# A change to a kernel

A Trainium2 kernel in raw Bass. Each change is traced through the code before it is run; then its result is given, and at the end why.

## The inputs

From the reference program:

~~~python
kernel_name = 'mk_decoder_preln_d2_seqx_r8_7937d3'
~~~

The reference program's inputs, by name, type and shape:

~~~text
x: float32 [4, 512, 128]
ctx_1024: float32 [4, 77, 128]
mask_BxSxS2_ik0: int32 [4, 512, 77]
L0_attn_Wq: float32 [128, 128]
L0_attn_bq: float32 [128]
L0_attn_Wk: float32 [128, 128]
L0_attn_bk: float32 [128]
L0_attn_Wv: float32 [128, 128]
L0_attn_bv: float32 [128]
L0_attn_Wo: float32 [128, 128]
L0_attn_bo: float32 [128]
L0_xattn_wq: float32 [128, 128]
L0_xattn_bq: float32 [128]
L0_xattn_wk: float32 [128, 128]
L0_xattn_bk: float32 [128]
L0_xattn_wv: float32 [128, 128]
L0_xattn_bv: float32 [128]
L0_xattn_wo: float32 [128, 128]
L0_xattn_bo: float32 [128]
L0_ffn_sw1: float32 [128, 256]
L0_ffn_sw2: float32 [128, 256]
L0_ffn_sw3: float32 [256, 128]
L0_ffn_ew1: float32 [8, 128, 256]
L0_ffn_ew2: float32 [8, 128, 256]
L0_ffn_ew3: float32 [8, 256, 128]
L0_ffn_rw: float32 [128, 8]
L0_ffn_rb: float32 [8]
L1_attn_Wq: float32 [128, 128]
L1_attn_Wk: float32 [128, 128]
L1_attn_Wv: float32 [128, 128]
L1_xattn_Wq: float32 [128, 128]
L1_xattn_Wk: float32 [128, 128]
L1_xattn_Wv: float32 [128, 128]
L1_xattn_gru_wi: float32 [384, 128]
L1_xattn_gru_wh: float32 [384, 128]
L1_xattn_gru_bi: float32 [384]
L1_xattn_gru_bh: float32 [384]
L1_xattn_slot_norm_w: float32 [128]
L1_xattn_input_norm_w: float32 [128]
L1_ffn_w_fc: float32 [512, 128]
L1_ffn_b_fc: float32 [512]
L1_ffn_w_proj: float32 [128, 512]
L1_ffn_b_proj: float32 [128]
~~~

## The kernel

This version passes the check below. Parts that the changes do not touch are left out, as marked.

~~~python
import math
from contextlib import ExitStack
import numpy as np
import concourse.bass as bass
from concourse import mybir
F32, F16, BF16 = mybir.dt.float32, mybir.dt.float16, mybir.dt.bfloat16
I32, U32 = mybir.dt.int32, mybir.dt.uint32
ALU, ACT, AX = mybir.AluOpType, mybir.ActivationFunctionType, mybir.AxisListType
P = 128
B, S, D = 4, 512, 128
T = S // P
C = 77
H, DH = 16, 8
GH = 4
NG = H // GH
EXPERTS, HID = 9, 256
ROUNDS = 3
FC = 512
BLK = 32
SCALE = 1.0 / math.sqrt(DH)
MASKED = -60000.0
LN_EPS, RMS_EPS = 1e-5, 1e-6
M_ROW, J_ROW, ROWS = 24, 25, 28
W_ALIBI, W_CROSS, W_LATE, W_ROUTE = 0, 512, 1024, 1408
W_UP = W_ROUTE + 8
W_COLS = W_UP + EXPERTS * 2 * HID
V_BQ0, V_BK0, V_BQ1, V_BK1, V_SLOT, V_INPUT, V_BI, V_BH, V_COLS = 0, 1, 2, 3, 4, 5, 6, 9, 12
R_BV0, R_BO0, R_BV1, R_BO1, R_FC, R_PROJ, R_RB, R_COLS = 0, 128, 256, 384, 512, 1024, 1152, 1160
K_ID, K_QH, K_QL, K_KH, K_KL, K_MASK, K_MASKT, K_COLS = 0, 128, 640, 1152, 1664, 2176, 2432, 2560
E_Q, E_K, E_V, E_WI, E_WH, E_COLS = 0, 128, 256, 384, 768, 1152
KINDS = ("alibi", "cross", "late")
PHASES = ("alibi", "cross", "moe", "late", "slots", "quant")
PREP = {"alibi": 4, "cross": 2, "late": 4, "moe": 2, "slots": 2, "quant": 2}
SLOT_CTX_USES = 3
MAX_UNITS = {"alibi": 12, "cross": 4, "late": 16}
POST = {"alibi": 2, "cross": 2, "late": 0}
CTX_USES = 3
EXP_UNITS = {"alibi": 6, "cross": 2, "late": 8}
PROB_SLOTS = {"alibi": 6, "cross": 4, "late": 8}
GROUPS = B * NG
CREDIT = 2
PV_CREDIT = 8
SET_UP = 11
LN_STEPS = 13
MOE_ADDS = 1 + T * (EXPERTS - 1)
def plan():
    base, ring, pair, group, high, adds, stages = {}, 0, 0, 0, 0, 0, 0
    for n, ph in enumerate(PHASES):
# ... lines 49 to 57 left out
        if ph in KINDS:
# ... lines 59 to 79 left out
def max_units(kind):
    if kind == "late":
        return [(g, t, 1, S) for t in range(T) for g in range(GH)]
    if kind == "cross":
        return [(g, 0, T, C) for g in range(GH)]
    return [(g, t, n, w) for t, n, w in ((3, 1, S), (2, 1, 3 * P), (0, 2, 2 * P)) for g in range(GH)]
def key_stages(kind):
    if kind == "late":
        return [[(k, 0, 0)] for k in range(T)]
    if kind == "cross":
        return [[(0, 0, 0)]]
    return [[(0, 0, 0)], [(1, P, 0), (3, 3 * P, 3 * P)], [(2, 2 * P, 0)]]
def stage_width(stage):
    return max(col + S - q0 for _, q0, col in stage)
MAX_CHUNK = {"alibi": (3, 3, 3, 3), "cross": (1, 1, 1, 1), "late": (4, 4, 4, 4)}
EXP_CHUNK = {"alibi": (2, 1, 2, 1), "cross": (1, 1, 0, 0), "late": (2, 2, 2, 2)}
def chunk(units, sizes, j):
    a = sum(sizes[:j])
    return list(enumerate(units))[a:a + sizes[j]]
def stages_of(kind, j):
    a = sum(EXP_CHUNK[kind][:j])
    z = a + EXP_CHUNK[kind][j]
    return range(a // 2, z // 2)
def max_use(kind, base, n, u):
    late = u < sum(MAX_CHUNK[kind][:2])
    return base + n * MAX_UNITS[kind] + u + max(0, n - 1 - late)
def out_use(kind, base, n):
    units = min((n + 2) * MAX_UNITS[kind] + sum(MAX_CHUNK[kind][:2]), GROUPS * MAX_UNITS[kind])
    return base + units + n
def at(use, kind, base, b, i, *a):
    if isinstance(b, int):
        return use(kind, base, b * NG + i, *a)
    return use(kind, base, NG + i, *a) + (b - 1) * NG * (MAX_UNITS[kind] + 1)
def bank_of(use, kind, base, b, i, *a):
    return use(kind, base, (b if isinstance(b, int) else 1) * NG + i, *a) % 2
def decoder(nc, w_split, w_down, w_slots, w_quant, vecs, rows, x_in, ctx_in, pen_in, penT_in,
            k16, k32, kj, out, phases=PHASES):
    base = plan()
    with ExitStack() as ctx:
        def sb(name, shape, dt=F32):
            return ctx.enter_context(nc.sbuf_tensor(name, shape, dt))
        def sem(name):
            return ctx.enter_context(nc.semaphore(name))
        sel_bank = ctx.enter_context(nc.psum_tensor("sel_bank", [P, 512], F32))
        sum_bank = ctx.enter_context(nc.psum_tensor("sum_bank", [P, 512], F32))
        ring_bank = ctx.enter_context(nc.psum_tensor("ring_bank", [P, 2, 512], F32))
        pair_bank = ctx.enter_context(nc.psum_tensor("pair_bank", [P, 2, 2, 512], F32))
# ... lines 127 to 133 left out
        stage = sb("stage", [P, W_COLS])
# ... lines 135 to 141 left out
        c16 = sb("c16", [P, K_COLS], F16)
        id32 = sb("id32", [P, P])
        seen = sb("seen", [P, P])
        qconst = sb("qconst", [P, NG + 1])
        krow = sb("krow", [1, P + S], F16)
        ones_row = sb("ones_row", [1, P])
        ones_col = sb("ones_col", [P, 1])
        zero_vec = sb("zero_vec", [P, 1])
        Qh, Ql = sb("Qh", [P, B, S], F16), sb("Ql", [P, B, S], F16)
        Kh, Kl = sb("Kh", [P, B, S], F16), sb("Kl", [P, B, S], F16)
        V = sb("V", [P, B, T, D])
        Vone, Vzero = (sb(n, [P, 2, T, GH, DH + 1]) for n in ("Vone", "Vzero"))
        only_sum = sb("only_sum", [P, DH + 1])
        sums = sb("sums", [P, S])
        Qr, Kf, Qf = sb("Qr", [P, NG, S], F16), sb("Kf", [P, NG, S], F16), sb("Qf", [P, NG, S], F16)
        Mneg = sb("Mneg", [P, 2, T, P], F16)
        probs = sb("probs", [P, 10, 2 * S])
        diag = sb("diag", [P, 8, 2, P])
        half = sb("half", [P, T])
        rden = sb("rden", [P, 2, T, GH])
        O = sb("O", [P, B, T, D])
        OTh, OTl = sb("OTh", [P, S], F16), sb("OTl", [P, S], F16)
        cx = sb("cx", [C, B, D])
        cTh, cTl = sb("cTh", [P, B * C], F16), sb("cTl", [P, B * C], F16)
        peni = diag[:].bitcast(I32).rearrange("p a b c -> p (a b c)")[:, 0:B * T * C]\
            .rearrange("p (b t c) -> p b t c", b=B, t=T)
        pen = sb("pen", [P, B, T, C], F16)
        penT = sb("penT", [C, B, S], F16)
        penTi = probs[0:C, 0:2, :].bitcast(I32).rearrange("p a (b c) -> p (a b) c", b=2)
        logit, top8 = sb("logit", [P, T, 8]), sb("top8", [P, T, 8])
# ... lines 172 to 176 left out
        hT, work, expo, reset, update = (room[:, i] for i in range(5))
# ... lines 178 to 182 left out
        nmax, esum, erec = sb("nmax", [C, B]), sb("esum", [C, B]), sb("erec", [C, B])
        brz = sb("brz", [P, 2])
        eps_vec = sb("eps_vec", [P, 1])
        gel = [probs[:, i] for i in range(2)]
        rounded = probs[:, 2]
        halves = probs[:, 3:10].rearrange("p a b -> p (a b)").bitcast(BF16)
        xq, xqT, wfcT, wprojT, wq16 = (halves[:, i * S:(i + 1) * S] for i in range(5))
        gq = [halves[:, (5 + 2 * i) * S:(7 + 2 * i) * S] for i in range(2)]
        gqT = [halves[:, (9 + 2 * i) * S:(11 + 2 * i) * S] for i in range(2)]
        identb = halves[:, 13 * S:13 * S + P]
        amax, magic = sb("amax", [P, 32]), sb("magic", [P, 32])
        names = """x_in c_in m_in out_done ready_split ready_pen ln_step a_ready a_free high
            s_ready s_free qsel_ready qr_done ksel_ready kf_done mt_ready qfin_done pv_done sums_taken v_staged
            rec_done diag_ready x_added post_sum gate_step gate_sub gate_exp gate_done silu_done
            down_ready moe_added var_done rstd_done set_up
            ctx_sq ctx_std ctx_rec ctx_norm slot_w e_h e_sq e_ms e_std e_rs e_rt e_sn e_q e_qs
            e_s e_nm e_exp e_r e_v e_ur e_t e_u e_rz e_gr e_gz e_n e_a e_c e_tn e_d e_e
            q_step wq_done wt_ready wt_done xq_done xt_ready xt_done g_taken q_ready""".split()
        sm = {n: sem(n) for n in names}
        loaded = [sem(f"loaded{i}") for i in range(7)]
        def slot_bank(b):
            return pair_bank[:, b // 2, b % 2]
        def side_bank(b):
            return ring_bank[:, b] if b < 2 else (sel_bank[:] if b == 2 else sum_bank[:])
        def wait_x(eng, ph, b):
            if ph == "moe":
                eng.wait_ge(sm["moe_added"], 1 + MOE_ADDS * (b + 1))
            elif ph == "slots":
                eng.wait_ge(sm["a_free"], CREDIT + base[ph]["ring"] + SLOT_CTX_USES + B + b + 1)
            elif POST.get(ph):
                eng.wait_ge(sm["a_free"], CREDIT + base[ph]["post"] + b * POST[ph] + 2)
            else:
                eng.wait_ge(sm["x_added"], base[ph]["adds"] + b + 1)
# ... lines 216 to 220 left out
        def _(sp):
            for b in range(B):
                sp.dma_start(x[:, b], x_in[:, b]).then_inc(sm["x_in"], 16)
            sp.dma_start(stage[:, 0:W_CROSS], w_split[:, 0:W_CROSS]).then_inc(loaded[0], 16)
            for dst, src in ((c16, k16), (id32, k32[:, 0:P]), (seen, k32[:, P:2 * P]), (qconst, k32[:, 2 * P:]), (krow, kj),
                             (vec, vecs), (row, rows)):
                sp.dma_start(dst[:], src).then_inc(sm["c_in"], 16)
            sp.dma_start(stage[:, W_CROSS:W_LATE], w_split[:, W_CROSS:W_LATE]).then_inc(loaded[1], 16)
            for dst, src in ((cx[:], ctx_in), (peni, pen_in), (penTi, penT_in)):
                sp.dma_start(dst, src).then_inc(sm["m_in"], 16)
            sp.dma_start(stage[:, W_LATE:W_ROUTE], w_split[:, W_LATE:W_ROUTE]).then_inc(loaded[2], 16)
            sp.dma_start(stage[:, W_ROUTE:W_COLS], w_split[:, W_ROUTE:W_COLS]).then_inc(loaded[3], 16)
            sp.dma_start(w3[:], w_down).then_inc(loaded[4], 16)
            sp.dma_start(we[:], w_slots).then_inc(loaded[5], 16)
# ... lines 235 to 241 left out
        def _(pool):
            nc.gpsimd.memset(half[:], -0.5).then_inc(sm["set_up"], 1)
            pool.wait_ge(sm["set_up"], 1)
            def split(i):
                a, z = ((0, W_CROSS), (W_CROSS, W_LATE), (W_LATE, W_ROUTE), (W_ROUTE, W_COLS))[i]
                pool.wait_ge(loaded[i], 16)
                nc.gpsimd.tensor_copy(wh[:, a:z], stage[:, a:z]).then_inc(sm["set_up"], 1)
                pool.wait_ge(sm["set_up"], i + 2)
                nc.gpsimd.tensor_tensor(wl[:, a:z], stage[:, a:z], wh[:, a:z], ALU.subtract)\
                    .then_inc(sm["ready_split"], 1)
            def root_variances(ph):
                with pool.Fori(0, B) as b:
                    pool.wait_ge(sm["var_done"], base[ph]["ln"] + b + 1)
                    nc.gpsimd.tensor_tensor(rstd[:], rstd[:], half[:], ALU.pow).then_inc(sm["rstd_done"], 1)
            def stage_values(ph):
                f, units = base[ph], EXP_UNITS[ph]
                m, tiles = (C, 1) if ph == "cross" else (P, T)
                pool.wait_ge(sm["a_free"], CREDIT + f["max"])
                with pool.Fori(0, B) as b:
                    for i in range(NG):
                        n = b * NG + i
                        pool.wait_ge(sm["pv_done"], PV_CREDIT + f["pv"] + (n - 1) * (units // 2))
                        src = V[0:m, b, 0:tiles, i * GH * DH:(i + 1) * GH * DH]\
                            .rearrange("p t (g d) -> p t g d", g=GH)
                        nc.gpsimd.tensor_copy(Vone[0:m, i % 2, 0:tiles, :, 0:DH], src).then_inc(sm["v_staged"], 1)
                        if ph != "late":
                            continue
                        nc.gpsimd.tensor_copy(Vzero[:, i % 2, :, :, 0:DH], src).then_inc(sm["v_staged"], 1)
                        for u in range(units):
                            pool.wait_ge(sm["s_free"], CREDIT + f["pair"] + n * units + u + 1)
                            k = u // 2
                            nc.gpsimd.tensor_tensor(
                                diag[:, u], probs[:, u].rearrange("p (r c) -> p r c", r=2)[:, :, k * P:(k + 1) * P],
                                seen[:].unsqueeze(1).to_broadcast([P, 2, P]), ALU.mult)\
                                .then_inc(sm["diag_ready"], 1)
            pool.wait_ge(sm["c_in"], 112)
            split(0)
            for ph in mains:
                root_variances(ph)
                if ph == "alibi":
                    pool.wait_ge(sm["m_in"], 48)
                    nc.gpsimd.tensor_scalar(pen[:], peni, 0, MASKED, ALU.is_equal, ALU.mult)\
                        .then_inc(sm["ready_pen"], 1)
                    nc.gpsimd.tensor_scalar(penT[:], penTi, 0, MASKED, ALU.is_equal, ALU.mult)\
                        .then_inc(sm["ready_pen"], 1)
                    for i in range(1, 4):
                        split(i)
                if ph in KINDS:
                    stage_values(ph)
        @block.scalar
        def _(act):
            def high_half(dst, u, par, bias=0.0, width=S):
                act.wait_ge(sm["a_ready"], u + 1)
                nc.scalar.activation(dst, ring_bank[:, par, :width], ACT.Identity, bias=bias)\
                    .then_inc(sm["high"], 1)
            def attention(ph):
                f = base[ph]
                if ph == "alibi":
                    act.wait_ge(sm["c_in"], 112)
                if ph == "cross":
# ... lines 302 to 316 left out
                NE = EXP_UNITS[ph]
# ... lines 318 to 321 left out
                def take_q(b, i):
                    act.wait_ge(sm["qsel_ready"], f["group"] + b * NG + i + 1)
                    nc.scalar.activation(Qr[:, i], sel_bank[:], ACT.Identity, bias=qc(i)).then_inc(sm["qr_done"], 1)
                def exps(b, i, j):
                    n = b * NG + i
                    for u, _ in chunk(range(NE), EXP_CHUNK[ph], j):
                        slot = (i * NE + u) % PROB_SLOTS[ph]
                        act.wait_ge(sm["s_ready"], f["pair"] + n * NE + u + 1)
                        act.wait_ge(sm["pv_done"], PV_CREDIT + f["pv"] + (n - behind) * (NE // 2) + u // 2 + 1)
                        width = widths[u // 2]
                        pair = pair_bank[:parts, (f["pair"] + i * NE + u) % 2]
                        nc.scalar.activation(
                            probs[:parts, slot].rearrange("p (a b) -> p a b", a=2)[:, :, 0:width],
                            pair[:, :, 0:width], ACT.Exp, scale=SCALE).then_inc(sm["s_free"], 1)
                def take_sums(b, i):
                    act.wait_ge(sm["pv_done"], PV_CREDIT + f["pv"] + (b * NG + i + 1) * (NE // 2))
                    nc.scalar.activation(sums[:], sum_bank[:], ACT.Identity).then_inc(sm["sums_taken"], 1)
                def step(b, i, select, first=False):
                    for j in range(4):
                        exps(b, i, j)
                        if j == 0 and not first:
                            take_sums(b + (i - 1) // NG, (i - 1) % NG)
                        if j == 0 and select:
                            take_q(b + (i + 2) // NG, (i + 2) % NG)
# ... lines 346 to 360 left out
            def moe():
                f = base["moe"]
                with act.Fori(0, B) as b:
                    high_half(xTh[:], f["ring"] + b * PREP["moe"], f["ring"] % 2)
                    act.wait_ge(sm["gate_sub"], b + 1)
                    nc.scalar.activation(ex[:], shifted[:], ACT.Exp).then_inc(sm["gate_exp"], 1)
                    for n in range(2 * EXPERTS):
                        act.wait_ge(sm["s_ready"], f["pair"] + b * 2 * EXPERTS + n + 1)
                        nc.scalar.activation(silu[:, n % 2, :], pair_bank[:, (f["pair"] + n) % 2, 0],
                                             ACT.Silu).then_inc(sm["silu_done"], 1)
# ... lines 371 to 402 left out
            def quant():
                f = base["quant"]
                with act.Fori(0, B) as b:
                    act.wait_ge(sm["xt_ready"], b + 1)
                    nc.scalar.activation(xqT, sel_bank[:].bitcast(BF16)[:, 0:S], ACT.Identity)\
                        .then_inc(sm["xt_done"], 1)
                    for h in range(2):
                        use = b * 2 + h
                        act.wait_ge(sm["g_taken"], use + 1)
                        act.wait_ge(sm["s_ready"], f["pair"] + use + 1)
                        nc.scalar.activation(gel[h], pair_bank[:, (f["pair"] + h) % 2].rearrange("p a b -> p (a b)"),
                                             ACT.Gelu).then_inc(sm["s_free"], 1)
# ... lines 415 to 424 left out
        def _(dve):
            nc.vector.memset(ones_row[:], 1.0).then_inc(sm["post_sum"], 1)
            nc.vector.memset(ones_col[:], 1.0).then_inc(sm["post_sum"], 1)
            nc.vector.memset(zero_vec[:], 0.0).then_inc(sm["post_sum"], 1)
            nc.vector.memset(Vone[:], 1.0).then_inc(sm["post_sum"], 1)
            nc.vector.memset(Vzero[:], 0.0).then_inc(sm["post_sum"], 1)
            nc.vector.memset(only_sum[:, 0:DH], 0.0).then_inc(sm["post_sum"], 1)
            nc.vector.memset(only_sum[:, DH:DH + 1], 1.0).then_inc(sm["post_sum"], 1)
            nc.vector.memset(sum_bank[:], 0.0).then_inc(sm["post_sum"], 1)
            nc.vector.memset(Mneg[:], 0.0).then_inc(sm["post_sum"], 1)
# ... lines 435 to 438 left out
            dve.sem_inc(sm["s_free"], CREDIT)
            dve.sem_inc(sm["sums_taken"], 1)
# ... lines 441 to 444 left out
            def layer_norm(b, ph):
# ... lines 446 to 451 left out
                dve.wait_ge(sm["ln_step"], n + T)
                nc.vector.tensor_tensor(mean2[:], stats[:, :, 1], stats[:, :, 4], ALU.add).then_inc(sm["ln_step"], 1)
                nc.vector.tensor_tensor(apart[:], stats[:, :, 1], stats[:, :, 4], ALU.subtract)\
                    .then_inc(sm["ln_step"], 1)
# ... lines 456 to 458 left out
                dve.wait_ge(sm["ln_step"], n + T + 3)
                nc.vector.tensor_scalar(mean[:], mean2[:], 0.5, None, ALU.mult).then_inc(sm["ln_step"], 1)
                nc.vector.scalar_tensor_tensor(out=apart[:], in0=apart[:], scalar=0.25, in1=apart[:],
                                               op0=ALU.mult, op1=ALU.mult).then_inc(sm["ln_step"], 1)
                dve.wait_ge(sm["ln_step"], n + T + 5)
                nc.vector.scalar_tensor_tensor(out=rstd[:], in0=spread[:], scalar=1.0 / D, in1=apart[:],
                                               op0=ALU.mult, op1=ALU.add).then_inc(sm["var_done"], 1)
                dve.wait_ge(sm["rstd_done"], base[ph]["ln"] + b + 1)
                for t in range(T):
                    nc.vector.tensor_scalar(xn[:, t, :], x[:, b, t, :], mean[:, t:t + 1], rstd[:, t:t + 1],
                                            ALU.subtract, ALU.mult).then_inc(sm["ln_step"], 1)
            def low_half(dst, hi, par, h, bias=None, width=S):
                dve.wait_ge(sm["high"], h + 1)
                src = ring_bank[:, par, 0:width]
                if bias is None:
                    nc.vector.tensor_tensor(dst, src, hi, ALU.subtract).then_inc(sm["a_free"], 1)
                else:
                    nc.vector.scalar_tensor_tensor(out=dst, in0=src, scalar=vec[:, bias:bias + 1], in1=hi,
                                                   op0=ALU.add, op1=ALU.subtract).then_inc(sm["a_free"], 1)
            def attention(ph):
                f = base[ph]
                mu = max_units(ph)
                NM = len(mu)
# ... lines 482 to 495 left out
                NH = {"alibi": 3, "cross": 2, "late": 3}[ph]
# ... lines 497 to 500 left out
                    low_half(xTl[:], xTh[:], p0, f["high"] + b * NH)
                    low_half(Ql[:, b], Qh[:, b], 1 - p0, f["high"] + b * NH + 1, bias=bq)
                    if ph != "cross":
                        low_half(Kl[:, b], Kh[:, b], p0, f["high"] + b * NH + 2,
                                 bias=V_BK0 if ph == "alibi" else None)
                        dve.wait_ge(sm["a_ready"], f["ring"] + b * PREP[ph] + 4)
                        nc.vector.tensor_copy(
                            V[:, b], ring_bank[:, 1 - p0].rearrange("p (t d) -> p t d", t=T))\
                            .then_inc(sm["a_free"], 1)
                kw = C if ph == "cross" else S
                def take_k(b, i):
                    dve.wait_ge(sm["ksel_ready"], f["group"] + b * NG + i + 1)
                    nc.vector.tensor_scalar(Kf[:, i, 0:kw], sel_bank[:, 0:kw], qconst[:, NG:NG + 1], None, ALU.add)\
                        .then_inc(sm["kf_done"], 1)
                def maxima(b, i, j):
                    for u, (g, t, tiles, w) in chunk(mu, MAX_CHUNK[ph], j):
                        dve.wait_ge(sm["a_ready"], at(max_use, ph, f["max"], b, i, u) + 1)
                        src = ring_bank[:, bank_of(max_use, ph, f["max"], b, i, u), 0:tiles * w]
                        nc.vector.tensor_reduce(Mneg[:, i % 2, t:t + tiles, 32 * g + M_ROW],
                                                src.rearrange("p (t k) -> p t k", t=tiles), AX.X, ALU.max,
                                                negate=True).then_inc(sm["a_free"], 1)
                def finish_q(b, i):
                    dve.wait_ge(sm["mt_ready"], f["group"] + b * NG + i + 1)
                    nc.vector.tensor_tensor(Qf[:, i], sel_bank[:].bitcast(F16)[:, 0:S], Qr[:, i], ALU.add)\
                        .then_inc(sm["qfin_done"], 1)
                def normalise(b, i):
                    dve.wait_ge(sm["a_ready"], at(out_use, ph, f["max"], b, i) + 1)
                    src = ring_bank[:, bank_of(out_use, ph, f["max"], b, i)]\
                        .rearrange("p (t g r) -> p t g r", t=T, g=GH)
                    nc.vector.reciprocal(rden[:, i % 2], src[:, :, :, DH]).then_inc(sm["rec_done"], 1)
                    dve.wait_ge(sm["rec_done"], f["group"] + b * NG + i + 1)
                    w = GH * DH
                    nc.vector.tensor_tensor(
                        O[:, b, :, i * w:(i + 1) * w].rearrange("p t (g d) -> p t g d", g=GH), src[:, :, :, 0:DH],
                        rden[:, i % 2].unsqueeze(3).to_broadcast([P, T, GH, DH]), ALU.mult).then_inc(sm["a_free"], 1)
                def step(b, i, first=False, ahead=2):
                    b1, i1, b2, i2 = b + (i + 1) // NG, (i + 1) % NG, b + (i + 2) // NG, (i + 2) % NG
                    for j in range(4):
                        if j < 3 and ahead:
                            if j == 2 and ahead == 2:
                                take_k(b2, i2)
                            maxima(b1, i1, j + 1)
                        if j == 3 and ahead == 2:
                            maxima(b2, i2, 0)
                        if j == 0 and not first:
                            normalise(b + (i - 1) // NG, (i - 1) % NG)
                    if ahead:
                        finish_q(b1, i1)
# ... lines 549 to 569 left out
                else:
                    with dve.Fori(0, B) as b:
                        dve.wait_ge(sm["a_free"], CREDIT + f["post"])
                        nc.vector.tensor_tensor(x[:, b], O[:, b], x[:, b], ALU.add).then_inc(sm["x_added"], 1)
            def moe():
                f = base["moe"]
                p0 = f["ring"] % 2
                flat = lambda b: x[:, b].rearrange("p t d -> p (t d)")
                with dve.Fori(0, B) as b:
# ... lines 579 to 581 left out
                    nc.vector.tensor_copy(logit[:], ring_bank[:, 1 - p0, 0:T * 8].rearrange("p (t e) -> p t e", t=T))\
                        .then_inc(sm["a_free"], 1)
                    dve.wait_ge(sm["a_free"], CREDIT + f["ring"] + b * PREP["moe"] + 2)
                    nc.vector.tensor_copy(gsum[:], logit[:, :, 0]).then_inc(sm["gate_step"], 1)
                    for t in range(T):
# ... lines 587 to 594 left out
                    dve.wait_ge(sm["gate_step"], g0 + 5)
                    nc.vector.tensor_tensor(keep[:], ex[:], keep[:], ALU.mult).then_inc(sm["gate_step"], 1)
                    dve.wait_ge(sm["gate_step"], g0 + 6)
                    nc.vector.tensor_reduce(gsum[:], keep[:], AX.X, ALU.add).then_inc(sm["gate_step"], 1)
                    dve.wait_ge(sm["gate_step"], g0 + 7)
                    nc.vector.reciprocal(grec[:], gsum[:]).then_inc(sm["gate_step"], 1)
                    dve.wait_ge(sm["gate_step"], g0 + 8)
                    nc.vector.tensor_tensor(gate[:], keep[:], grec[:].unsqueeze(2).to_broadcast([P, T, 8]),
                                            ALU.mult).then_inc(sm["gate_done"], 1)
                    def add_expert(e):
                        dve.wait_ge(sm["down_ready"], b * EXPERTS + e + 1)
                        if e == 0:
                            nc.vector.tensor_tensor(flat(b), sum_bank[:], flat(b), ALU.add)\
                                .then_inc(sm["moe_added"], 1)
                            return
                        dve.wait_ge(sm["moe_added"], 1 + b * MOE_ADDS + 1 + T * (e - 1))
                        dve.wait_ge(sm["gate_done"], b + 1)
                        for t in range(T):
                            nc.vector.scalar_tensor_tensor(
                                out=x[:, b, t], in0=sum_bank[:, t * D:(t + 1) * D], scalar=gate[:, t, e - 1:e],
                                in1=x[:, b, t], op0=ALU.mult, op1=ALU.add).then_inc(sm["moe_added"], 1)
# ... lines 616 to 718 left out
            def quant():
# ... lines 720 to 723 left out
                for k, dst in enumerate((wfcT, wprojT)):
                    quantise(wq16, wqn[:, k], FC // BLK, k, "wq_done")
                    dve.wait_ge(sm["wt_ready"], k + 1)
                    nc.vector.tensor_copy(dst, sel_bank[:].bitcast(BF16)[:, 0:S]).then_inc(sm["wt_done"], 1)
                with dve.Fori(0, B) as b:
                    layer_norm(b, "quant")
                    dve.wait_ge(sm["ln_step"], (f["ln"] + b + 1) * LN_STEPS)
                    quantise(xq, xn[:].rearrange("p t d -> p (t d)"), S // BLK, 2 + b * 3, "xq_done")
                    for h in range(2):
                        dve.wait_ge(sm["s_free"], CREDIT + f["pair"] + b * 2 + h + 1)
                        quantise(gq[h], gel[h], 2 * FC // BLK, 3 + b * 3 + h, "g_taken")
                        dve.wait_ge(sm["a_ready"], f["ring"] + b * 2 + h + 1)
# ... lines 736 to 738 left out
                    nc.vector.tensor_tensor(x[:, b].rearrange("p t d -> p (t d)"), sum_bank[:],
                                            x[:, b].rearrange("p t d -> p (t d)"), ALU.add).then_inc(sm["x_added"], 1)
            for ph in mains:
                if ph in KINDS:
# ... lines 743 to 750 left out
        def _(pe):
            pe.sem_inc(sm["pv_done"], PV_CREDIT)
            pe.wait_ge(sm["post_sum"], SET_UP)
            pe.wait_ge(sm["c_in"], 112)
            def products(dst, pairs, done=None):
                for n, (lhsT, rhs) in enumerate(pairs):
                    last = nc.tensor.matmul(dst, lhsT, rhs, start=(n == 0), stop=(n == len(pairs) - 1))
                if done is not None:
                    last.then_inc(done, 1)
                return last
            def take_bank(u):
                pe.wait_ge(sm["a_free"], u + 1)
            def transpose_x(ph, b):
                f = base[ph]
                u = f["ring"] + b * PREP[ph]
                pe.wait_ge(sm["ln_step"], (f["ln"] + b + 1) * LN_STEPS)
                take_bank(u)
                for t in range(T):
                    last = nc.tensor.transpose(ring_bank[:, f["ring"] % 2, t * P:(t + 1) * P], xn[:, t, :], id32[:])
                last.then_inc(sm["a_ready"], 1)
                return u
            def split_pairs(w, lo, hi, n=D):
                return [(wh[:, w:w + n], hi), (wh[:, w:w + n], lo), (wl[:, w:w + n], hi)]
            def token_rows(dst, lo, hi, w, bias, n=D):
                pairs = [(hi, wh[:, w:w + n]), (lo, wh[:, w:w + n]), (hi, wl[:, w:w + n])]
                if bias is not None:
                    pairs.append((ones_row[0:1, 0:dst.shape[0]], row[0:1, bias:bias + n]))
                return products(dst, pairs)
            def attention(ph):
# ... lines 780 to 782 left out
                bo = {"alibi": R_BO0, "cross": R_BO1}.get(ph)
                pe.wait_ge(sm["ready_split"], w_ready[ph])
                if ph == "cross":
                    c0 = f["ctx"]
# ... lines 787 to 790 left out
                    last.then_inc(sm["a_ready"], 1)
                    pe.wait_ge(sm["a_free"], CREDIT + c0 + 1)
                    take_bank(c0 + 1)
                    products(ring_bank[:, (c0 + 1) % 2, 0:B * C], split_pairs(w0 + D, cTl[:], cTh[:]), sm["a_ready"])
# ... lines 795 to 800 left out
                with pe.Fori(0, B) as b:
                    u = transpose_x(ph, b)
                    pe.wait_ge(sm["a_free"], CREDIT + u + 1)
                    take_bank(u + 1)
                    products(ring_bank[:, 1 - p0], split_pairs(w0, xTl[:], xTh[:]), sm["a_ready"])
                    if ph != "cross":
                        take_bank(u + 2)
                        products(ring_bank[:, p0], split_pairs(w0 + D, xTl[:], xTh[:]), sm["a_ready"])
                        take_bank(u + 3)
                        for t in range(T):
                            last = token_rows(ring_bank[:, 1 - p0, t * D:(t + 1) * D], xTl[:, t * P:(t + 1) * P],
                                              xTh[:, t * P:(t + 1) * P], w0 + 2 * D, bv)
                        last.then_inc(sm["a_ready"], 1)
                mu, stages = max_units(ph), key_stages(ph)
                NE = EXP_UNITS[ph]
                rows_in_use = ROWS if ph == "alibi" else M_ROW + 1
                kw = C if ph == "cross" else S
                def select_q(b, i):
                    products(sel_bank[:], [(c16[:, K_QH + i * P:K_QH + (i + 1) * P], Qh[:, b]),
                                           (c16[:, K_QL + i * P:K_QL + (i + 1) * P], Ql[:, b])], sm["qsel_ready"])
                def select_k(b, i):
                    pe.wait_ge(sm["qr_done"], f["group"] + b * NG + i + 1)
                    pairs = [(c16[:, K_KH + i * P:K_KH + (i + 1) * P], Kh[:, b, 0:kw]),
                             (c16[:, K_KL + i * P:K_KL + (i + 1) * P], Kl[:, b, 0:kw])]
                    if ph == "alibi":
                        pairs.append((krow[0:1, 0:P], krow[0:1, P:P + S]))
                    products(sel_bank[:, 0:kw], pairs, sm["ksel_ready"])
                def maxima(b, i, j):
                    if j == 0:
                        pe.wait_ge(sm["kf_done"], f["group"] + b * NG + i + 1)
                    for u, (g, t0, tiles, w) in chunk(mu, MAX_CHUNK[ph], j):
                        take_bank(at(max_use, ph, f["max"], b, i, u))
                        bank = ring_bank[:, bank_of(max_use, ph, f["max"], b, i, u)]
                        r = slice(32 * g, 32 * g + rows_in_use)
                        for t in range(t0, t0 + tiles):
                            dst = bank[:, (t - t0) * w:(t - t0 + 1) * w]
                            last = nc.tensor.matmul(dst, Qr[r, i, t * P:(t + 1) * P], Kf[r, i, 0:w],
                                                    start=True, stop=(ph != "cross"))
                            if ph == "alibi":
                                last = nc.tensor.matmul(dst[:, t * P:w], ident16, c16[:, K_MASK:K_MASK + w - t * P],
                                                        start=False, stop=True, skip_group_check=True)
                            elif ph == "cross":
                                last = nc.tensor.matmul(dst, ident16, pen[:, b, t, :], start=False, stop=True)
                        last.then_inc(sm["a_ready"], 1)
                def turn_maxima(b, i, others):
                    pe.wait_ge(sm["a_free"], CREDIT + at(max_use, ph, f["max"], b, i, MAX_UNITS[ph] - 1) + 1)
                    pe.wait_ge(sm["kf_done"], f["group"] + others)
                    for t in range(T):
                        last = nc.tensor.transpose(sel_bank[:].bitcast(F16)[:, t * P:(t + 1) * P],
                                                   Mneg[:, i % 2, t, :], ident16)
                    last.then_inc(sm["mt_ready"], 1)
                def scores(b, i, j):
                    n = b * NG + i
                    if j == 0:
                        pe.wait_ge(sm["qfin_done"], f["group"] + n + 1)
                    for u, _ in chunk(range(NE), EXP_CHUNK[ph], j):
                        pe.wait_ge(sm["s_free"], f["pair"] + n * NE + u + 1)
                        pair = pair_bank[:, (f["pair"] + i * NE + u) % 2]
                        m = C if ph == "cross" else P
                        heads = [(2 * (u % 2) + h, pair[0:m, h]) for h in range(2)]
                        for k, q0, c in stages[u // 2]:
                            for g, dst in heads:
                                r = slice(32 * g, 32 * g + rows_in_use)
                                last = nc.tensor.matmul(dst[:, c:c + S - q0], Kf[r, i, k * P:k * P + m], Qf[r, i, q0:S],
                                                        start=True, stop=(ph != "cross"))
                            for g, dst in heads:
                                if ph == "alibi":
                                    last = nc.tensor.matmul(dst[:, c:c + P], ident16, c16[:, K_MASKT:K_MASKT + P],
                                                            start=False, stop=True, skip_group_check=True)
                                elif ph == "cross":
                                    last = nc.tensor.matmul(dst[:, c:c + S - q0], ident16[0:C, 0:C], penT[:, b, :],
                                                            start=False, stop=True)
                        last.then_inc(sm["s_ready"], 1)
                def sum_values(b, i, s):
                    n = b * NG + i
                    if s == 0:
                        pe.wait_ge(sm["sums_taken"], 1 + f["group"] + n)
                        pe.wait_ge(sm["v_staged"], f["group"] + (n + 1) * (2 if ph == "late" else 1))
                    pe.wait_ge(sm["s_free"], CREDIT + f["pair"] + n * NE + 2 * s + 2)
                    if ph == "late":
                        pe.wait_ge(sm["diag_ready"], n * NE + 2 * s + 2)
                    m = C if ph == "cross" else P
                    def part(weights, q0, q1, moving):
                        nonlocal first, last
                        for g in range(GH):
                            last = nc.tensor.matmul(sum_bank[32 * g:32 * g + DH + 1, q0:q1], weights(g), moving(g),
                                                    start=first, stop=True, skip_group_check=True)
                        first = False
                    first, last = (s == 0), None
                    for k, q0, c in stages[s]:
# ... lines 891 to 900 left out
                        if hi < S:
                            part(v1, hi, S, pr(hi, S))
                    last.then_inc(sm["pv_done"], 1)
                def turn_sums(b, i):
                    pe.wait_ge(sm["sums_taken"], 1 + f["group"] + b * NG + i + 1)
                    take_bank(at(out_use, ph, f["max"], b, i))
                    bank = ring_bank[:, bank_of(out_use, ph, f["max"], b, i)]
                    for t in range(T):
                        last = nc.tensor.transpose(bank[:, t * P:(t + 1) * P], sums[:, t * P:(t + 1) * P], id32[:])
                    last.then_inc(sm["a_ready"], 1)
                def step(b, i, first=False, ahead=2):
                    n = b * NG + i
                    b1, i1, b2, i2 = b + (i + 1) // NG, (i + 1) % NG, b + (i + 2) // NG, (i + 2) % NG
                    for j in range(4):
                        scores(b, i, j)
                        if j == 0 and ahead == 2:
                            select_q(b2, i2)
                        if j < 3 and ahead:
                            maxima(b1, i1, j + 1)
                        if j == 0 and not first:
                            turn_sums(b + (i - 1) // NG, (i - 1) % NG)
                        if j == 1 and ahead == 2:
                            select_k(b2, i2)
                        if j == 3 and ahead == 2:
                            maxima(b2, i2, 0)
                        if j:
                            for s in stages_of(ph, j - 1):
                                sum_values(b, i, s)
                    if ahead:
                        turn_maxima(b1, i1, n + 3 if ahead == 2 else GROUPS)
                    for s in stages_of(ph, 3):
                        sum_values(b, i, s)
                pe.wait_ge(sm["a_free"], CREDIT + f["max"])
                if f["group"]:
                    pe.wait_ge(sm["qfin_done"], f["group"])
                select_q(0, 0)
                select_k(0, 0)
                pe.wait_ge(sm["kf_done"], f["group"] + 1)
                select_q(0, 1)
                select_k(0, 1)
# ... lines 941 to 952 left out
                if POST[ph]:
                    for b in range(B):
                        u = f["post"] + b * POST[ph]
                        pe.wait_ge(sm["a_free"], CREDIT + out_use(ph, f["max"], (b + 1) * NG - 1) + 1)
                        take_bank(u)
                        for t in range(T):
# ... lines 959 to 979 left out
                    def up(n):
                        use = f["pair"] + b * 2 * EXPERTS + n
                        pe.wait_ge(sm["s_free"], use + 1)
                        w = W_UP + (n // 2) * 2 * HID + (n % 2) * P
                        pair = pair_bank[:, (f["pair"] + n) % 2]
                        products(pair[:, 0], split_pairs(w, xTl[:], xTh[:]))
                        products(pair[:, 1], split_pairs(w + HID, xTl[:], xTh[:]), sm["s_ready"])
                    def down(e):
                        pe.wait_ge(sm["s_free"], CREDIT + f["pair"] + b * 2 * EXPERTS + 2 * e + 2)
                        pe.wait_ge(sm["moe_added"], 1 + b * MOE_ADDS + (1 + T * (e - 1) if e else 0))
                        for t in range(T):
                            last = products(sum_bank[:, t * D:(t + 1) * D],
                                            [(hid[:, e % 3, h, t * P:(t + 1) * P], w3[:, e, h, :]) for h in range(2)])
                        last.then_inc(sm["down_ready"], 1)
# ... lines 994 to 1059 left out
            def quant():
# ... lines 1061 to 1069 left out
                with pe.Fori(0, B) as b:
# ... lines 1071 to 1076 left out
                    for h in range(2):
                        pe.wait_ge(sm["s_free"], f["pair"] + b * 2 + h + 1)
                        for j in range(2):
                            t = 2 * h + j
                            last = products(pair_bank[:, (f["pair"] + h) % 2, j],
                                            [(xqT[:, t * P:(t + 1) * P], wfcT),
                                             (ones_row[:], row[0:1, R_FC:R_FC + FC])])
                        last.then_inc(sm["s_ready"], 1)
                    for h in range(2):
                        u = f["ring"] + b * 2 + h
# ... lines 1087 to 1092 left out
                        last.then_inc(sm["a_ready"], 1)
                        pe.wait_ge(sm["a_free"], CREDIT + u + 1)
                        for j in range(2):
                            t = 2 * h + j
# ... lines 1097 to 1109 left out
def lay_out(i):
# ... lines 1111 to 1131 left out
    k16 = np.zeros((P, K_COLS), np.float16)
    k16[:, K_ID:K_ID + P] = np.eye(P)
    for i_ in range(NG):
        for gg in range(GH):
            for r in range(3 * DH):
                d = (i_ * GH + gg) * DH + r % DH
                col = i_ * P + 32 * gg + r
                k16[d, (K_QL if r // DH == 1 else K_QH) + col] = 1
                k16[d, (K_KL if r // DH == 2 else K_KH) + col] = 1
    later = np.triu(np.ones((P, P)), 1) * MASKED
    k16[:, K_MASK:K_MASK + P] = later
    k16[:, K_MASK + P:K_MASK + 2 * P] = MASKED
    k16[:, K_MASKT:K_MASKT + P] = later.T
    k32 = np.zeros((P, 2 * P + NG + 1), np.float32)
    k32[:, 0:P] = np.eye(P)
    k32[:, P:2 * P] = np.triu(np.ones((P, P)))
    kj = np.zeros((1, P + S), np.float16)
    start = 2.0 ** (-2.0 ** (-(math.log2(H) - 3)))
    for i_ in range(NG):
        for gg in range(GH):
            rest = float(np.float32(start * start ** (i_ * GH + gg))) / SCALE
            for r in range(3):
                part = float(np.float16(rest))
                k32[32 * gg + J_ROW + r, 2 * P + i_] = part
                rest -= part
                kj[0, 32 * gg + J_ROW + r] = 1
    for gg in range(GH):
# ... lines 1159 to 1166 left out
def kernel(**inputs):
# ... lines 1168 to 1171 left out
    for name, a in lay_out(inputs).items():
        a = np.ascontiguousarray(a)
        arrays[name + "_dram"] = a
        args.append(nc.dram_tensor(name + "_dram", a.shape, mybir.dt.from_np(a.dtype), kind="ExternalInput").ap())
    args.append(nc.dram_tensor("out_dram", (P, B, T, D), F32, kind="ExternalOutput").ap())
# ... lines 1177 to 1180 left out
~~~

## The check

Each version is built for the chip and then run in the instruction-level simulator with its race detector on. The run must end, and the outputs must be finite and agree with the reference within bounds. A version can fail by a data race, a semaphore race, a deadlock, NaN or inf, wrong values, a read of memory that it has not written, or a refusal by the build. The simulator fills memory that was never written with NaN and refuses most reads of bytes that still belong to an earlier tile. The race detector takes semaphore waits and drains, with what follows from them, as order. Queue order serves between TensorE's matmuls and transposes, except in the row-tile case below; on another engine it does not order a compute instruction's write after an earlier compute instruction's read, whatever the distance. It also counts as data races, when nothing orders them, two engines on one PSUM bank and 32-partition quadrant, reads included; two matmuls from different row tiles of one tiling mode into one bank and quadrant; and two Pool instructions in which different Q7 cores both read or both write the same 16 partitions, the cores being counted from each operand's start partition. A wait on an engine's compute instruction covers its earlier compute instructions. Most reads of SBUF or PSUM bytes last written under another tensor's name are refused, padding included.

## Change 1, to the kernel above

~~~diff
--- before.py
+++ after.py
@@ -26,7 +26,7 @@
 W_COLS = W_UP + EXPERTS * 2 * HID
 V_BQ0, V_BK0, V_BQ1, V_BK1, V_SLOT, V_INPUT, V_BI, V_BH, V_COLS = 0, 1, 2, 3, 4, 5, 6, 9, 12
 R_BV0, R_BO0, R_BV1, R_BO1, R_FC, R_PROJ, R_RB, R_COLS = 0, 128, 256, 384, 512, 1024, 1152, 1160
-K_ID, K_QH, K_QL, K_KH, K_KL, K_MASK, K_MASKT, K_COLS = 0, 128, 640, 1152, 1664, 2176, 2432, 2560
+K_ID, K_QH, K_QL, K_KH, K_KL, K_MASK, K_MASKT, K_HEAD, K_COLS = 0, 128, 640, 1152, 1664, 2176, 2432, 2560, 2564
 E_Q, E_K, E_V, E_WI, E_WH, E_COLS = 0, 128, 256, 384, 768, 1152
 KINDS = ("alibi", "cross", "late")
 PHASES = ("alibi", "cross", "moe", "late", "slots", "quant")
@@ -153,9 +153,12 @@
         Vone, Vzero = (sb(n, [P, 2, T, GH, DH + 1]) for n in ("Vone", "Vzero"))
         only_sum = sb("only_sum", [P, DH + 1])
         sums = sb("sums", [P, S])
-        Qr, Kf, Qf = sb("Qr", [P, NG, S], F16), sb("Kf", [P, NG, S], F16), sb("Qf", [P, NG, S], F16)
+        Qr, Kf, Qf = sb("Qr", [P, NG, S], F16), sb("Kf", [P, 2, S], F16), sb("Qf", [P, NG, S], F16)
         Mneg = sb("Mneg", [P, 2, T, P], F16)
         probs = sb("probs", [P, 10, 2 * S])
+        alone = {ph: r.rearrange("p (i g s) -> p i g s", i=NG, g=GH) for ph, r in (
+            ("alibi", probs[:, 6:10].bitcast(F16).rearrange("p a b -> p (a b)")),
+            ("cross", stage[:, 0:4096].bitcast(F16)), ("late", stage[:, 0:4096].bitcast(F16)))}
         diag = sb("diag", [P, 8, 2, P])
         half = sb("half", [P, T])
         rden = sb("rden", [P, 2, T, GH])
@@ -192,7 +195,7 @@
         identb = halves[:, 13 * S:13 * S + P]
         amax, magic = sb("amax", [P, 32]), sb("magic", [P, 32])
         names = """x_in c_in m_in out_done ready_split ready_pen ln_step a_ready a_free high
-            s_ready s_free qsel_ready qr_done ksel_ready kf_done mt_ready qfin_done pv_done sums_taken v_staged
+            s_ready s_free qsel_ready qr_done ksel_ready kf_done mt_ready qfin_done pv_done sums_taken v_staged alone_done
             rec_done diag_ready x_added post_sum gate_step gate_sub gate_exp gate_done silu_done
             down_ready moe_added var_done rstd_done set_up
             ctx_sq ctx_std ctx_rec ctx_norm slot_w e_h e_sq e_ms e_std e_rs e_rt e_sn e_q e_qs
@@ -256,24 +259,42 @@
             def stage_values(ph):
                 f, units = base[ph], EXP_UNITS[ph]
                 m, tiles = (C, 1) if ph == "cross" else (P, T)
+                kw = C if ph == "cross" else S
+                def keys_alone(b, i):
+                    pool.wait_ge(sm["kf_done"], f["group"] + b * NG + i + 1)
+                    nc.gpsimd.tensor_tensor(
+                        alone[ph][:, i, :, 0:kw], Kf[:, i % 2, 0:kw].unsqueeze(1).to_broadcast([P, GH, kw]),
+                        c16[:, K_HEAD:K_HEAD + GH].unsqueeze(2).to_broadcast([P, GH, kw]), ALU.mult)\
+                        .then_inc(sm["alone_done"], 1)
+                def step(b, i, select=True):
+                    n = b * NG + i
+                    pool.wait_ge(sm["pv_done"], PV_CREDIT + f["pv"] + (n - 1) * (units // 2))
+                    src = V[0:m, b, 0:tiles, i * GH * DH:(i + 1) * GH * DH]\
+                        .rearrange("p t (g d) -> p t g d", g=GH)
+                    nc.gpsimd.tensor_copy(Vone[0:m, i % 2, 0:tiles, :, 0:DH], src).then_inc(sm["v_staged"], 1)
+                    b2, i2 = b + (i + 2) // NG, (i + 2) % NG
+                    if ph != "late":
+                        if select:
+                            keys_alone(b2, i2)
+                        return
+                    nc.gpsimd.tensor_copy(Vzero[:, i % 2, :, :, 0:DH], src).then_inc(sm["v_staged"], 1)
+                    for u in range(units):
+                        if u == units // 2 and select:
+                            keys_alone(b2, i2)
+                        pool.wait_ge(sm["s_free"], CREDIT + f["pair"] + n * units + u + 1)
+                        k = u // 2
+                        nc.gpsimd.tensor_tensor(
+                            diag[:, u], probs[:, u].rearrange("p (r c) -> p r c", r=2)[:, :, k * P:(k + 1) * P],
+                            seen[:].unsqueeze(1).to_broadcast([P, 2, P]), ALU.mult)\
+                            .then_inc(sm["diag_ready"], 1)
+                keys_alone(0, 0)
+                keys_alone(0, 1)
                 pool.wait_ge(sm["a_free"], CREDIT + f["max"])
-                with pool.Fori(0, B) as b:
+                with pool.Fori(0, B - 1) as b:
                     for i in range(NG):
-                        n = b * NG + i
-                        pool.wait_ge(sm["pv_done"], PV_CREDIT + f["pv"] + (n - 1) * (units // 2))
-                        src = V[0:m, b, 0:tiles, i * GH * DH:(i + 1) * GH * DH]\
-                            .rearrange("p t (g d) -> p t g d", g=GH)
-                        nc.gpsimd.tensor_copy(Vone[0:m, i % 2, 0:tiles, :, 0:DH], src).then_inc(sm["v_staged"], 1)
-                        if ph != "late":
-                            continue
-                        nc.gpsimd.tensor_copy(Vzero[:, i % 2, :, :, 0:DH], src).then_inc(sm["v_staged"], 1)
-                        for u in range(units):
-                            pool.wait_ge(sm["s_free"], CREDIT + f["pair"] + n * units + u + 1)
-                            k = u // 2
-                            nc.gpsimd.tensor_tensor(
-                                diag[:, u], probs[:, u].rearrange("p (r c) -> p r c", r=2)[:, :, k * P:(k + 1) * P],
-                                seen[:].unsqueeze(1).to_broadcast([P, 2, P]), ALU.mult)\
-                                .then_inc(sm["diag_ready"], 1)
+                        step(b, i)
+                for i in range(NG):
+                    step(B - 1, i, i < NG - 2)
             pool.wait_ge(sm["c_in"], 112)
             split(0)
             for ph in mains:
@@ -510,7 +531,7 @@
                 kw = C if ph == "cross" else S
                 def take_k(b, i):
                     dve.wait_ge(sm["ksel_ready"], f["group"] + b * NG + i + 1)
-                    nc.vector.tensor_scalar(Kf[:, i, 0:kw], sel_bank[:, 0:kw], qconst[:, NG:NG + 1], None, ALU.add)\
+                    nc.vector.tensor_scalar(Kf[:, i % 2, 0:kw], sel_bank[:, 0:kw], qconst[:, NG:NG + 1], None, ALU.add)\
                         .then_inc(sm["kf_done"], 1)
                 def maxima(b, i, j):
                     for u, (g, t, tiles, w) in chunk(mu, MAX_CHUNK[ph], j):
@@ -813,7 +834,6 @@
                         last.then_inc(sm["a_ready"], 1)
                 mu, stages = max_units(ph), key_stages(ph)
                 NE = EXP_UNITS[ph]
-                rows_in_use = ROWS if ph == "alibi" else M_ROW + 1
                 kw = C if ph == "cross" else S
                 def select_q(b, i):
                     products(sel_bank[:], [(c16[:, K_QH + i * P:K_QH + (i + 1) * P], Qh[:, b]),
@@ -827,14 +847,13 @@
                     products(sel_bank[:, 0:kw], pairs, sm["ksel_ready"])
                 def maxima(b, i, j):
                     if j == 0:
-                        pe.wait_ge(sm["kf_done"], f["group"] + b * NG + i + 1)
+                        pe.wait_ge(sm["alone_done"], f["group"] + b * NG + i + 1)
                     for u, (g, t0, tiles, w) in chunk(mu, MAX_CHUNK[ph], j):
                         take_bank(at(max_use, ph, f["max"], b, i, u))
                         bank = ring_bank[:, bank_of(max_use, ph, f["max"], b, i, u)]
-                        r = slice(32 * g, 32 * g + rows_in_use)
                         for t in range(t0, t0 + tiles):
                             dst = bank[:, (t - t0) * w:(t - t0 + 1) * w]
-                            last = nc.tensor.matmul(dst, Qr[r, i, t * P:(t + 1) * P], Kf[r, i, 0:w],
+                            last = nc.tensor.matmul(dst, Qr[:, i, t * P:(t + 1) * P], alone[ph][:, i, g, 0:w],
                                                     start=True, stop=(ph != "cross"))
                             if ph == "alibi":
                                 last = nc.tensor.matmul(dst[:, t * P:w], ident16, c16[:, K_MASK:K_MASK + w - t * P],
@@ -860,9 +879,8 @@
                         heads = [(2 * (u % 2) + h, pair[0:m, h]) for h in range(2)]
                         for k, q0, c in stages[u // 2]:
                             for g, dst in heads:
-                                r = slice(32 * g, 32 * g + rows_in_use)
-                                last = nc.tensor.matmul(dst[:, c:c + S - q0], Kf[r, i, k * P:k * P + m], Qf[r, i, q0:S],
-                                                        start=True, stop=(ph != "cross"))
+                                last = nc.tensor.matmul(dst[:, c:c + S - q0], alone[ph][:, i, g, k * P:k * P + m],
+                                                        Qf[:, i, q0:S], start=True, stop=(ph != "cross"))
                             for g, dst in heads:
                                 if ph == "alibi":
                                     last = nc.tensor.matmul(dst[:, c:c + P], ident16, c16[:, K_MASKT:K_MASKT + P],
@@ -1142,6 +1160,8 @@
     k16[:, K_MASK:K_MASK + P] = later
     k16[:, K_MASK + P:K_MASK + 2 * P] = MASKED
     k16[:, K_MASKT:K_MASKT + P] = later.T
+    for gg in range(GH):
+        k16[32 * gg:32 * (gg + 1), K_HEAD + gg] = 1
     k32 = np.zeros((P, 2 * P + NG + 1), np.float32)
     k32[:, 0:P] = np.eye(P)
     k32[:, P:2 * P] = np.triu(np.ones((P, P)))
~~~

### Trace

1. The hunks, in order:
   - The constants add `K_HEAD` = 2560 and set `K_COLS` = 2564, so c16 and k16 grow.
   - `Kf` shrinks from NG to 2 slots. `alone` is added as fp16 views of `probs[:, 6:10]` (alibi) and `stage[:, 0:4096]` (cross, late).
   - A semaphore `alone_done` is added.
   - Pool's `stage_values` gains `keys_alone`, two calls before the loop, and a peeled last batch.
   - DVE `take_k` writes `Kf[:, i % 2]`.
   - PE `maxima` waits on `alone_done` and multiplies all 128 rows of Qr with `alone`. `scores` does likewise with Qf, and `rows_in_use` goes.
   - `lay_out` writes four head-mask columns.

2. Sizes. `probs[:, 6:10]` is 4·1024 fp32 = 16384 bytes = 8192 fp16, and i·g·s = 4·4·512 = 8192. `stage[:, 0:4096]` is also 8192 fp16, and W_COLS = 1416 + 4608 = 6024 covers it. Kf loses 2048 bytes per partition and c16 gains 8, so space falls. The views keep the names `probs` and `stage`, and Pool writes every byte that PE reads.

3. Operand legality. `keys_alone` is `nc.gpsimd.tensor_tensor` on SBUF fp16: output [128, 4, kw], one input with step 0 over heads, the other with step 0 over keys. No PSUM is touched; the Trainium skill's PSUM page forbids GpSimd there. All operands start at partition 0, so core k stays on its own 16 partitions. Multiplying by 0 or 1 is exact in fp16. The K_HEAD columns arrive with c16, and Pool waits `c_in` 112 first.

4. Does widening the contraction alter values? For head g, `alone` equals Kf on rows 32g..32g+31 and zero elsewhere. Other heads' rows add finite·0. Qr and Kf cover all 128 rows because the selection matrices have 128 columns per i. Selected rows are r < 24, so rows 24..31 hold only constants (plus krow for alibi). Rows 25..27 in cross and late were excluded before. Kf there is 0 plus `qconst[:, NG]`, since krow enters only for alibi. Rows 28..31 get no selection, and the printed slope loop fills only 25..27. The writer of column NG is in left-out lines; its printed use, with M_ROW as the ones row, is consistent with zero on rows 25..31. Mneg was memset to 0 and is written only at columns 32g+24, so Qf's extra rows add nothing. Its row 24 is a finite negated maximum. The values agree.

5. Counts of `alone_done` per phase: two before the loop, 3·4 = 12 in Fori(0, 3), then steps n = 12 and 13 with select true. That makes 16 = GROUPS. First trip, n = 0: it makes group 2 in slot 2. Middle trip, n = 6 (b = 1, i = 2): b2 = 2, i2 = 0, group 8. Last making, n = 13: b2 = 3, i2 = 3, group 15. PE `maxima(n, 0)` waits `f["group"] + n + 1`, so each wait names its own group. Only Pool increments the semaphore.

6. Can DVE overwrite a Kf slot while Pool reads it? `take_k(n+2)` writes slot n % 2, which Pool read for n. DVE waits `ksel_ready` for n+2, which PE raises in step n at j = 1. PE's `maxima(n+1, 0)` came earlier, in step n-1 at j = 3, and waited `alone_done` ≥ group + n + 2, covering groups n and n+1. For n = 0 that call belongs to the left-out opening, but step 0 begins group 1's maxima at chunk 1, so chunk 0 lies before it. At a phase change, PE has already waited for all 16 copies. The chain closes it.

7. Can Pool overwrite `alone` while PE reads? Group n+2 goes to slot (i+2) % 4, last used by n-2. Pool waits `kf_done` group + n + 3, hence DVE's copy, hence PE's `select_k(n+2)` in step n. All scores of n-2 were issued in step n-2; the Trainium skill's TensorE page says matmuls complete in program order. The wait therefore covers those reads.

8. Stage bytes. Pool's split reads reach columns 0..6023, and cross then writes within 0..4095. Does anything beyond queue order separate them? Alibi's Pool instructions follow split(3) and raise `alone_done`; PE waits on them, then produces `ksel_ready`, DVE `kf_done`, and Pool waits that before the cross write. This covers the earlier split reads. The DMA writes were awaited through `loaded[0..3]`. Cross to late follows the step 7 chain. Whether a left-out alias also uses stage cannot be settled from the printed lines.

9. Probs bytes. Alibi exps use slots 0..5; `penTi` uses 0..1. Late exps later write slots 6 and 7, after `s_ready` from PE instructions that follow alibi's reads. Quant's `halves` comes later still. No printed user overlaps alibi's slots 6..9 during that phase.

10. Deadlock at the opening. Pool waits `kf_done` group + 1; PE gets there by `select_q(0,0)` and `select_k(0,0)`, which need no Pool result from this phase. Group 1 follows after `kf_done`. The `a_free` wait after the two copies is already met by then. `root_variances` stands ahead unchanged.

11. Deadlock in a middle trip. Pool stages V for n, then waits `kf_done` n+3. PE reaches `select_k(n+2)` at j = 1 before its first `sum_values`; DVE copies at j = 2, after maxima chunks 1 and 2, which PE issued by j = 1. PE then waits the copy at j = 3. In late, Pool makes diagonals u = 0..3 first. These satisfy `sum_values` stages 0 and 1, which need diag_ready 2 and 4 at j = 1 and j = 2. The copy precedes u = 4, so PE's j = 3 maxima does not wait on diagonals needing later scores. In the last two steps PE and DVE use lower `ahead`, matching select false.

12. Removed waits. PE's `kf_done` wait in maxima also protected sel_bank; `alone_done` implies it through Pool, and `turn_maxima` keeps its own `kf_done` wait. Next `select_q(n+2)` follows `qfin_done` in scores. Bank clearing order in maxima and scores stays the same, and full-height operands put these matmuls in one row tile.

13. Forecast: no fault follows from the printed lines. The riskiest access is the two-slot Kf overwrite, closed by `pe.wait_ge(sm["alone_done"], f["group"] + b * NG + i + 1)` ahead of the next `select_k`. What remains is unseen aliasing of stage or probs and the unseen constants of column NG.

Verdict before the run: it passes the check (chance of passing: 83 in 100).

### Result

The version passed the check.

## Why change 1 passed

A near version failed with a data race:

~~~text
RaceCondition: Serialization hazard (Pool instruction with Q7 core 0 reading SBUF partitions 32-47 then Pool instruction with Q7 core 2 reading SBUF partitions 32-47): the earlier instruction is Pool instruction #29 and engine Pool is only synchronized with Pool instructions through #23 when the current instruction issues; two Q7 cores both reading, or both writing, the same 16 SBUF partitions at the same time can corrupt data and hang the Pool engine (seen on trn2 hardware). Make the Pool engine wait for the earlier instruction's completion before it issues the current one.
Earlier instruction:
[cut]
~~~

From that version to this one (the hunks that bear on the fault; 5 others are left out):

~~~diff
--- before.py
+++ after.py
@@ -27,5 +27,5 @@
 V_BQ0, V_BK0, V_BQ1, V_BK1, V_SLOT, V_INPUT, V_BI, V_BH, V_COLS = 0, 1, 2, 3, 4, 5, 6, 9, 12
 R_BV0, R_BO0, R_BV1, R_BO1, R_FC, R_PROJ, R_RB, R_COLS = 0, 128, 256, 384, 512, 1024, 1152, 1160
-K_ID, K_QH, K_QL, K_KH, K_KL, K_MASK, K_MASKT, K_COLS = 0, 128, 640, 1152, 1664, 2176, 2432, 2560
+K_ID, K_QH, K_QL, K_KH, K_KL, K_MASK, K_MASKT, K_HEAD, K_COLS = 0, 128, 640, 1152, 1664, 2176, 2432, 2560, 2564
 E_Q, E_K, E_V, E_WI, E_WH, E_COLS = 0, 128, 256, 384, 768, 1152
 KINDS = ("alibi", "cross", "late")
@@ -263,11 +263,8 @@
                 def keys_alone(b, i):
                     pool.wait_ge(sm["kf_done"], f["group"] + b * NG + i + 1)
-                    for g in range(GH):
-                        r = slice(32 * g, 32 * (g + 1))
-                        nc.gpsimd.tensor_copy(alone[ph][r, i, g, 0:kw], Kf[r, i % 2, 0:kw])\
-                            .then_inc(sm["alone_done"], 1)
-                keys_alone(0, 0)
-                keys_alone(0, 1)
-                pool.wait_ge(sm["a_free"], CREDIT + f["max"])
+                    nc.gpsimd.tensor_tensor(
+                        alone[ph][:, i, :, 0:kw], Kf[:, i % 2, 0:kw].unsqueeze(1).to_broadcast([P, GH, kw]),
+                        c16[:, K_HEAD:K_HEAD + GH].unsqueeze(2).to_broadcast([P, GH, kw]), ALU.mult)\
+                        .then_inc(sm["alone_done"], 1)
                 def step(b, i, select=True):
                     n = b * NG + i
@@ -1165,4 +1161,6 @@
     k16[:, K_MASK + P:K_MASK + 2 * P] = MASKED
     k16[:, K_MASKT:K_MASKT + P] = later.T
+    for gg in range(GH):
+        k16[32 * gg:32 * (gg + 1), K_HEAD + gg] = 1
     k32 = np.zeros((P, 2 * P + NG + 1), np.float32)
     k32[:, 0:P] = np.eye(P)
~~~

The likeliest break is Pool's masking of the keys. The code that keeps it right is one `tensor_tensor` over all 128 partitions: `Kf[:, i % 2, 0:kw]` times `c16[:, K_HEAD:K_HEAD + GH]` into `alone[ph][:, i, :, 0:kw]`. Every operand starts at partition 0, so core k keeps the same 16 partitions as in the neighbouring full-height copies. The `K_HEAD` columns do the head selection by value.

The near version selected by partition: `r = slice(32 * g, 32 * (g + 1))` with `tensor_copy(alone[ph][r, i, g, 0:kw], Kf[r, i % 2, 0:kw])`. With g = 1 the operand starts at 32, so core 0 reads partitions 32-47. The message names exactly that for Pool instruction #29. Core 2 reads 32-47 only from an operand that starts at 0; the second instruction is likely the `Vone` staging copy. Pool was synchronized only through #23.

The deciding rule comes from the message and the check: two Q7 cores must not both read, or both write, the same 16 partitions unordered, the cores being counted from the operand's start. The skill's GPSIMD page supports the background: consecutive Pool instructions are no barrier between cores.

The two-slot `Kf` is held separately by PE's `alone_done` wait ahead of the next `select_k`.

The trace in hindsight. The forecast was right. Step 3 decided it: all new Pool operands start at partition 0, which is what the near version broke.

Step 10 is false in "which need no Pool result from this phase": `select_q(0,0)` reads queries projected from the layer norm, and DVE waits `rstd_done`, which Pool's `root_variances(ph)` raises in the same phase. That call stands before `stage_values`, so no cycle follows.

The counts recompute: 2 + 12 + 2 = 16 copies, 8192 fp16 per view, 2048 bytes freed in `Kf`, `W_COLS` 6024.

Step 4 rested on a guess about column NG of `qconst`, and step 8 left hidden aliases of `stage` open. The pass settles both for this check only; the chip was not run.

To carry over. When a Pool instruction is added among full-height ones, compare each operand's start partition with its unordered Pool neighbours: a slice from 32 puts core 0 on partitions that core 2 serves from start 0. A mask over all partitions avoids that shift.
